# Output phase reworked: the gated FFN result is built in x_ring, and x is added by accumulating DMAs from DRAM

A Trainium2 kernel in raw Bass, reviewed for correctness before it was run.

## The reference

~~~python
import numpy as np
import jax
import jax.numpy as jnp
def _softmax(x, axis=-1):
    return jax.nn.softmax(x, axis=axis)
def _gelu(x):
    return jax.nn.gelu(x, approximate=True)
def _silu(x):
    return jax.nn.silu(x)
def _sigmoid(x):
    return jax.nn.sigmoid(x)
def _layernorm(x, axis=-1, eps=1e-05):
    m = jnp.mean(x, axis=axis, keepdims=True)
    v = jnp.var(x, axis=axis, keepdims=True)
    return (x - m) / jnp.sqrt(v + eps)
def _scatter_add(tgt, idx, src, axis=0):
    return tgt.at[idx].add(src)
def _segment_sum(src, seg, n):
    return jax.ops.segment_sum(src, seg, n)
kernel_name = 'mk_recurrent_d1_jaxref_r4_ec451e'
def setup_inputs(seed: int=0):
    np.random.seed(seed)
    _w = jnp.asarray
    def _L0_attn_setup():
        import jax, jax.numpy as jnp
        import numpy as np
        B, S, D = (4, 512, 256)
        key = jax.random.key(seed)
        kx, kq, kk, kv = jax.random.split(key, 4)
        bound = float(np.sqrt(6.0 / (D + D)))
        return {'x': jax.random.normal(kx, (B, S, D), dtype=jnp.float32), 'WQ': jax.random.uniform(kq, (D, D), jnp.float32, -bound, bound), 'WK': jax.random.uniform(kk, (D, D), jnp.float32, -bound, bound), 'WV': jax.random.uniform(kv, (D, D), jnp.float32, -bound, bound)}
    _L0_attn_in = _L0_attn_setup()
    def _L0_ffn_setup():
        import jax, jax.numpy as jnp
        import numpy as np
        E = 8
        G = 4
        LG = 2
        TOPK = 2
        ROUTE_SCALE = 1.0
        def _grouped_mm(x, w, counts):
            counts = counts.astype(jnp.int32)
            if hasattr(jax.lax, 'ragged_dot'):
                return jax.lax.ragged_dot(x, w, counts)
            offs = jnp.cumsum(counts)
            eid = jnp.searchsorted(offs, jnp.arange(x.shape[0]), side='right')
            oh = jax.nn.one_hot(eid, w.shape[0], dtype=x.dtype)
            return jnp.einsum('nd,ne,edh->nh', x, oh, w)
        key = jax.random.key(seed)
        ks = jax.random.split(key, 8)
        bs, slen, dim, hid, shid = (2, 512, 256, 128, 256)
        std = 0.02
        return {'x': jax.random.normal(ks[0], (bs, slen, dim), jnp.float32), 'w_gate': jax.random.normal(ks[1], (E, dim), jnp.float32) * std, 'w1': jax.random.normal(ks[2], (E, dim, hid), jnp.float32) * std, 'w2': jax.random.normal(ks[3], (E, hid, dim), jnp.float32) * std, 'w3': jax.random.normal(ks[4], (E, dim, hid), jnp.float32) * std, 'sw1': jax.random.normal(ks[5], (shid, dim), jnp.float32) * std, 'sw2': jax.random.normal(ks[6], (dim, shid), jnp.float32) * std, 'sw3': jax.random.normal(ks[7], (shid, dim), jnp.float32) * std, 'expert_bias': jnp.zeros((E,), jnp.float32)}
    _L0_ffn_in = _L0_ffn_setup()
    _d = {'L0_attn_x': _L0_attn_in['x'], 'L0_attn_WQ': _L0_attn_in['WQ'], 'L0_attn_WK': _L0_attn_in['WK'], 'L0_attn_WV': _L0_attn_in['WV'], 'L0_ffn_w_gate': _L0_ffn_in['w_gate'], 'L0_ffn_w1': _L0_ffn_in['w1'], 'L0_ffn_w2': _L0_ffn_in['w2'], 'L0_ffn_w3': _L0_ffn_in['w3'], 'L0_ffn_sw1': _L0_ffn_in['sw1'], 'L0_ffn_sw2': _L0_ffn_in['sw2'], 'L0_ffn_sw3': _L0_ffn_in['sw3'], 'L0_ffn_expert_bias': _L0_ffn_in['expert_bias']}
    _x0 = _d['L0_attn_x']
    _d['L0_attn_x'] = jax.random.normal(jax.random.fold_in(jax.random.key(seed), 1), (8, 512, 256), dtype=_x0.dtype)
    del _x0
    return _d
def reference(L0_attn_x, L0_attn_WQ, L0_attn_WK, L0_attn_WV, L0_ffn_w_gate, L0_ffn_w1, L0_ffn_w2, L0_ffn_w3, L0_ffn_sw1, L0_ffn_sw2, L0_ffn_sw3, L0_ffn_expert_bias):
    def _L0_attn_ref(x, WQ, WK, WV):
        import jax, jax.numpy as jnp
        import numpy as np
        B, S, D = (4, 512, 256)
        dk = WQ.shape[1]
        q = x @ WQ
        k = x @ WK
        v = x @ WV
        scores = jnp.einsum('bsd,btd->bst', q, k) / jnp.sqrt(jnp.asarray(dk, x.dtype))
        s = x.shape[1]
        causal = jnp.tril(jnp.ones((s, s), dtype=bool))
        scores = jnp.where(causal[None, :, :], scores, jnp.asarray(-jnp.inf, x.dtype))
        attention = jax.nn.softmax(scores, axis=-1)
        return jnp.einsum('bst,btd->bsd', attention, v)
    def _L0_ffn_ref(x, w_gate, w1, w2, w3, sw1, sw2, sw3, expert_bias):
        import jax, jax.numpy as jnp
        import numpy as np
        E = 8
        G = 4
        LG = 2
        TOPK = 2
        ROUTE_SCALE = 1.0
        def _grouped_mm(x, w, counts):
            counts = counts.astype(jnp.int32)
            if hasattr(jax.lax, 'ragged_dot'):
                return jax.lax.ragged_dot(x, w, counts)
            offs = jnp.cumsum(counts)
            eid = jnp.searchsorted(offs, jnp.arange(x.shape[0]), side='right')
            oh = jax.nn.one_hot(eid, w.shape[0], dtype=x.dtype)
            return jnp.einsum('nd,ne,edh->nh', x, oh, w)
        bs, slen, dim = x.shape
        xf = x.reshape(-1, dim)
        N = xf.shape[0]
        logits = xf @ w_gate.T
        scores = jax.nn.softmax(logits.astype(jnp.float32), axis=-1)
        original = scores
        s = (scores + expert_bias).reshape(N, G, E // G)
        group_scores = jax.lax.top_k(s, 2)[0].sum(-1)
        top_groups = jax.lax.top_k(group_scores, LG)[1]
        keep = jnp.zeros((N, G), bool).at[jnp.arange(N)[:, None], top_groups].set(True)
        masked = jnp.where(keep[:, :, None], s, -jnp.inf).reshape(N, E)
        topk_idx = jax.lax.top_k(masked, TOPK)[1]
        weights = (jnp.take_along_axis(original, topk_idx, axis=1) * ROUTE_SCALE).astype(x.dtype)
        counts = jnp.bincount(topk_idx.reshape(-1), length=E)
        flat_idx = topk_idx.reshape(-1)
        routed_in = xf[flat_idx]
        routed_in = (routed_in.astype(jnp.float32) * weights.reshape(-1, 1)).astype(x.dtype)
        h = jax.nn.silu(_grouped_mm(routed_in, w1, counts)) * _grouped_mm(routed_in, w3, counts)
        routed_out = _grouped_mm(h, w2, counts)
        shared = jax.nn.silu(xf @ sw1.T) * (xf @ sw3.T) @ sw2.T
        out = shared.at[flat_idx].add(routed_out)
        return out.reshape(bs, slen, dim)
    x = L0_attn_x
    xn = _layernorm(x, axis=-1)
    s = _L0_attn_ref(xn, L0_attn_WQ, L0_attn_WK, L0_attn_WV)
    g = _silu(_L0_ffn_ref(xn, L0_ffn_w_gate, L0_ffn_w1, L0_ffn_w2, L0_ffn_w3, L0_ffn_sw1, L0_ffn_sw2, L0_ffn_sw3, L0_ffn_expert_bias))
    x = x + s * g
    return x
_drawn_inputs = setup_inputs
def setup_inputs(seed=0):
    import zlib
    import numpy as np
    out = dict(_drawn_inputs(seed))
    spreads = {'L0_ffn_expert_bias': (0.0, 0.8)}
    factors = {'L0_attn_WQ': 8.0,
     'L0_attn_WK': 8.0,
     'L0_attn_WV': 8.0,
     'L0_ffn_w_gate': 8.0,
     'L0_ffn_w1': 8.0,
     'L0_ffn_w2': 8.0,
     'L0_ffn_w3': 8.0,
     'L0_ffn_sw1': 8.0,
     'L0_ffn_sw2': 8.0,
     'L0_ffn_sw3': 8.0}
    for name, (base, spread) in spreads.items():
        noise = np.random.default_rng([zlib.crc32(name.encode()), seed]).standard_normal(out[name].shape)
        drawn = base * np.exp(spread * noise) if base else spread * noise
        out[name] = jnp.asarray(drawn.astype(out[name].dtype))
    for name, factor in factors.items():
        out[name] = (out[name] * factor).astype(out[name].dtype)
    return out
~~~

## The kernel before

This version passed the check below.

Parts that the change does not touch are left out, as marked.

~~~python
from contextlib import ExitStack
import concourse.bass as bass
import concourse.mybir as mybir
F32 = mybir.dt.float32
F32R = mybir.dt.float32r
BF16 = mybir.dt.bfloat16
ALU = mybir.AluOpType
ACT = mybir.ActivationFunctionType
AX = mybir.AxisListType
P = 128
EPS = 1e-5
MASKED = -3.0e38
DROPPED = 1.0e38
def build(nc, x, WQ, WK, WV, w_gate, w1, w2, w3, sw1, sw2, sw3, expert_bias, out):
    B, S, D = x.shape
    E, _, H = w1.shape
    T = S // P
    C = D // P
    NT = B * T
    NTOK = B * S
    VG = D + E
    K = 2
    NR = NT * K
    RB = NR // B
    RG = RB // 2
    PAIRS = E * E
    G = 4
    assert S == 512 and D == 256 and H == P and E == 8 and PAIRS == 64 and RG == 4
    with ExitStack() as ctx:
        def sb(name, shape, dt=F32):
            return ctx.enter_context(nc.sbuf_tensor(name, shape, dt))
        def sem(name):
            return ctx.enter_context(nc.semaphore(name))
        bank = [ctx.enter_context(nc.psum_tensor(f"bank{i}", [P, 512], F32)) for i in range(8)]
# ... lines 35 to 62 left out
        WVG_lo = sb("WVG_lo", [P, C, VG], F32R)
        x_ring = sb("x_ring", [P, 2, T, D])
        xn = sb("xn", [P, T, D])
        probs = sb("probs", [P, 2, S])
# ... lines 67 to 75 left out
        XT, VV, QT, PT = 2 * C * S, 2 * 2 * T * VG, 2 * C * S, 2 * 2 * S
# ... lines 77 to 81 left out
        SW, HT, SS, OH, PO = 2 * 3 * C * D, 2 * C * S, 2 * RG * 2 * H, RG * P, 2 * RG * PAIRS
# ... lines 83 to 94 left out
        A_T = sb("A_T", [P, P], F32R)
        B_T = sb("B_T", [P, PAIRS])
# ... lines 97 to 99 left out
        h_full = w13_flat[:, C * S:2 * C * S].rearrange("p (c s) -> p c s", c=C)
        gate = w13_flat[:, 2 * C * S:3 * C * S].rearrange("p (t d) -> p t d", t=T)
        row_silu = w13_flat[:, 3 * C * S:4 * C * S].rearrange("p (g r d) -> p g r d", g=2, r=RG)
        w_rows = sb("w_rows", [P, NR])
# ... lines 104 to 109 left out
        RT = NT * E
# ... lines 111 to 116 left out
        rank = scratch(T * G).rearrange("p (t g) -> p t g", t=T)
        left = scratch(T * E).rearrange("p (t e) -> p t e", t=T)
        best = scratch(T * E).rearrange("p (t e) -> p t e", t=T)
        picked = scratch(T * K * E).rearrange("p (t k e) -> p t k e", t=T, k=K)
        w_picked = scratch(T * K * E).rearrange("p (t k e) -> p t k e", t=T, k=K)
        largest = scratch(T)
        e_of = sb("e_of", [P, NT, K])
        at_least = sb("at_least", [P, NT, K, E], BF16)
        ends = sb("ends", [P, E])
        at_or_past = raw_flat[:, 0:NR * (E - 1)].rearrange("p (r e) -> p r e", e=E - 1)
        g_of = raw_flat[:, 2 * RT:2 * RT + NR]
        sum_w, pair_out = raw_flat[:, 0:H], raw_flat[:, H:H + PAIRS]
        names = """x0_half0 x0_half1 w_loaded x_loaded out_stored last_stored experts_loaded
            const_part const_ready wq_turned wq_ready wk_ready m_summed m_hi_ready m_ready wvg_hi wvg_ready gate_turned
            stats_part stats_done rstd_part rstd_done centered xn0_tiles xn_done x_turned x_hi x_lo xT_copied
            v_summed v_hi v_lo logits_kept q_summed q_hi q_lo scores_done max_done exp_done
            p_turned pT_hi pT_lo pv_done inv_done attn_kept
            sw_turned sw_hi sw_ready xn8_ready tables_summed b_kept a_split a_turned a_ready
            route logits_max shifted route_exp inv_sum scored counted rows_ready
            h1_done h3_done h_silu_done h_mult_done h_hi h_lo o_done gate_done gated summed
            bc_done one_hot_done gathered rows_silu rows_hi rows_lo pair_one_hot_done accumulated0 accumulated1
            inv_part wqk_loaded sum_ready sum_turned pairs_ready last_tile_done last_gate_done last_gated last_summed bias_loaded""".split()
        s = {n: sem(n) for n in names}
        x_v = x.rearrange("b (t p) d -> b p t d", p=P)
        out_v = out.rearrange("b (t p) d -> b p t d", p=P)
        block = ctx.enter_context(nc.Block())
        LOOP1 = B - 2
        LAST_PIECES = (slice(0, 2), slice(2, 3), slice(3, 4))
        WARM_UP = 18
        ROUTE = 20
        ROUTED = 2 + ROUTE * B
        def sequence(i):
            return 0 if isinstance(i, int) and i == B - 1 else i + 1
        @block.sync
        def _(sp):
            def load_x(b, slot_b):
                sp.dma_start(x_ring[:, slot_b % 2, :, :], x_v[b, :, :, :]).then_inc(s["x_loaded"], 16)
            for half in range(2):
                t2 = slice(2 * half, 2 * half + 2)
                sp.dma_start(x_ring[:, 0, t2, :], x_v[0, :, t2, :]).then_inc(s[f"x0_half{half}"], 16)
            for n, w in enumerate((WQ, WK)):
                sp.dma_start(raw_qkv[:, n, :, :], w.rearrange("(c p) k -> p c k", p=P)).then_inc(s["wqk_loaded"], 16)
            sp.dma_start(raw_qkv[:, 2, :, :], WV.rearrange("(c p) k -> p c k", p=P)).then_inc(s["w_loaded"], 16)
            sp.dma_start(raw_gate[:, :], w_gate).then_inc(s["w_loaded"], 16)
            sp.dma_start(bias_bc[:, :], expert_bias.unsqueeze(0).to_broadcast([P, E])).then_inc(s["bias_loaded"], 16)
            load_x(1, 1)
            def copy_xT(b):
                sp.wait_ge(s["x_lo"], C * (b + 1))
                for h, dst in enumerate((xT_hi_all, xT_lo_all)):
                    sp.dma_start(dst[:, b, :, :].bitcast(F32), xT[:, h, :, :].bitcast(F32)).then_inc(s["xT_copied"], 16)
            def step(b):
                sp.wait_ge(s["xn_done"], b + 1)
                sp.wait_ge(s["x_loaded"], 16 * b + 16)
                load_x(b + 2, b)
                copy_xT(b)
            step(0)
            for n, w in enumerate((sw1, sw3, sw2)):
                sp.dma_start(raw_sw[:, n, :, :], w.rearrange("(c p) k -> p c k", p=P)).then_inc(s["experts_loaded"], 16)
            for n, w in enumerate((w1, w3)):
                sp.dma_start(w13[:, n, :, :, :], w.rearrange("e (c p) h -> p e c h", p=P)).then_inc(s["experts_loaded"], 16)
            sp.dma_start(w2_sb[:, :, :], w2.rearrange("e h d -> h e d")).then_inc(s["experts_loaded"], 16)
            with sp.Fori(1, LOOP1) as b:
                step(b)
            copy_xT(B - 2)
            copy_xT(B - 1)
            def reload_x(i):
                sp.wait_ge(s["x_loaded"], 16 * (B + i - 1))
                load_x(sequence(i), i)
            sp.wait_ge(s["xn_done"], B)
            reload_x(0)
            reload_x(1)
            def store(i):
                sp.wait_ge(s["summed"], i + 1)
                sp.dma_start(out_v[sequence(i), :, :, :], x_ring[:, i % 2, :, :]).then_inc(s["out_stored"], 16)
                sp.wait_ge(s["out_stored"], 16 * (i + 1))
            with sp.Fori(0, B - 3) as i:
                store(i)
                reload_x(i + 2)
            store(B - 3)
            reload_x(B - 1)
            store(B - 2)
            for n in (1, 0, 2):
                tiles = LAST_PIECES[n]
                if n == 0:
                    sp.wait_ge(s["summed"], B)
                else:
                    sp.wait_ge(s["last_summed"], n)
                sp.dma_start(out_v[0, :, tiles, :], x_ring[:, (B - 1) % 2, tiles, :]).then_inc(s["last_stored"], 16)
            sp.wait_ge(s["last_stored"], 16 * len(LAST_PIECES))
        @block.gpsimd
        def _(pool):
            def made(ins):
                ins.then_inc(s["const_part"], 1)
            made(nc.gpsimd.memset(ident[:, :], 0.0))
            made(nc.gpsimd.memset(causal_bf[:, :], 0.0))
            made(nc.gpsimd.memset(before[:, :, :], 1.0))
            made(nc.gpsimd.memset(neg_half[:, :], -0.5))
            made(nc.gpsimd.memset(eps[:, :], EPS))
            made(nc.gpsimd.memset(zero_bf[:, :], 0.0))
            made(nc.gpsimd.memset(ones_bf[:, :], 1.0))
            pool.wait_ge(s["const_part"], 7)
            made(nc.gpsimd.affine_select(out=ident[:, :], in_=ident[:, :], compare_op=ALU.not_equal, fill=1.0, base=0,
                                         pattern=[[-1, P]], channel_multiplier=1))
            made(nc.gpsimd.affine_select(out=causal_bf[:, :], in_=causal_bf[:, :], compare_op=ALU.is_ge, fill=MASKED,
                                         base=0, pattern=[[-1, P]], channel_multiplier=1))
            made(nc.gpsimd.affine_select(out=before[:, :, :], in_=before[:, :, :], compare_op=ALU.is_ge, fill=0.0, base=-1,
                                         pattern=[[1, G], [-1, G]], channel_multiplier=0))
            pool.wait_ge(s["const_part"], 10)
            nc.gpsimd.tensor_copy(ident_bf[:, :], ident[:, :]).then_inc(s["const_ready"], 1)
            def rstd_of(b):
                pool.wait_ge(s["stats_done"], b + 1)
                nc.gpsimd.tensor_tensor(var_eps[:, :], mv[:, :, 1], eps[:, :], ALU.add).then_inc(s["rstd_part"], 1)
                pool.wait_ge(s["rstd_part"], b + 1)
                if not isinstance(b, int) or b > 0:
                    pool.wait_ge(s["xn_done"], b)
                nc.gpsimd.tensor_tensor(rstd[:, :], var_eps[:, :], neg_half[:, :], ALU.pow).then_inc(s["rstd_done"], 1)
            def normalise(n, half):
                t2 = slice(2 * half, 2 * half + 2)
                if half == 0:
                    pool.wait_ge(s["x_turned"], C * n)
                nc.gpsimd.tensor_tensor(xn[:, t2, :], x_ring[:, n % 2, t2, :], mv[:, t2, 0:1].to_broadcast([P, 2, D]),
                                        ALU.subtract).then_inc(s["centered"], 1)
                pool.wait_ge(s["centered"], 2 * n - 3 + half)
                ins = nc.gpsimd.tensor_tensor(xn[:, t2, :], xn[:, t2, :], rstd[:, t2].unsqueeze(2).to_broadcast([P, 2, D]),
                                              ALU.mult)
                if half == 1:
                    ins.then_inc(s["xn_done"], 1)
            def iota(dst, pattern, base, mult):
                nc.gpsimd.iota(dst, pattern=pattern, base=base, channel_multiplier=mult,
                               allow_small_or_imprecise_dtypes=True).then_inc(s["const_ready"], 1)
            rstd_of(0)
# ... lines 248 to 252 left out
            def keep_logits(b):
                pool.wait_ge(s["v_lo"], T * (b + 1))
                nc.gpsimd.tensor_tensor(logits[:, bass.ds(b * T, T), :], v_ring[:, b % 2, 0, :, D:VG].bitcast(F32),
                                        v_ring[:, b % 2, 1, :, D:VG].bitcast(F32), ALU.add).then_inc(s["logits_kept"], 1)
            def shift_logits(b):
                tiles = bass.ds(b * T, T)
                pool.wait_ge(s["logits_max"], b + 1)
                nc.gpsimd.tensor_tensor(ra[:, tiles, :], logits[:, tiles, :], l_max[:, tiles].unsqueeze(2).to_broadcast([P, T, E]),
                                        ALU.subtract).then_inc(s["shifted"], 1)
            def score(b):
                tiles = bass.ds(b * T, T)
                pool.wait_ge(s["inv_sum"], b + 1)
                nc.gpsimd.tensor_tensor(rc[:, tiles, :], rb[:, tiles, :], l_inv[:, tiles].unsqueeze(2).to_broadcast([P, T, E]),
                                        ALU.mult).then_inc(s["scored"], 1)
                pool.wait_ge(s["scored"], 3 * b + 1)
                nc.gpsimd.tensor_tensor(rs[:, tiles, :], rc[:, tiles, :], bias_bc[:, :].unsqueeze(1).to_broadcast([P, T, E]),
                                        ALU.add).then_inc(s["scored"], 1)
                pool.wait_ge(s["scored"], 3 * b + 2)
                both = rs[:, tiles, :].rearrange("p t (g u) -> p t g u", u=2)
                nc.gpsimd.tensor_tensor(gs[:, tiles, :], both[:, :, :, 0], both[:, :, :, 1], ALU.add).then_inc(s["scored"], 1)
            rstd_of(1)
            keep_logits(0)
            pool.wait_ge(s["bias_loaded"], 16)
            with pool.Fori(0, LOOP1) as b:
                shift_logits(b)
                rstd_of(b + 2)
                normalise(b + 2, 0)
                normalise(b + 2, 1)
                score(b)
                keep_logits(b + 1)
            shift_logits(B - 2)
            score(B - 2)
            keep_logits(B - 1)
            shift_logits(B - 1)
            score(B - 1)
            def add_x(i):
                pool.wait_ge(s["x_loaded"], 16 * (B + i))
                pool.wait_ge(s["gated"], 2 * (i + 1))
                slot = x_ring[:, i % 2, :, :]
                nc.gpsimd.tensor_tensor(slot, slot, gate[:, :, :], ALU.add).then_inc(s["summed"], 1)
            with pool.Fori(0, B - 1) as i:
                add_x(i)
            pool.wait_ge(s["x_loaded"], 16 * (2 * B - 1))
            pool.wait_ge(s["last_gated"], 1)
            slot = x_ring[:, (B - 1) % 2, LAST_PIECES[0], :]
            nc.gpsimd.tensor_tensor(slot, slot, gate[:, LAST_PIECES[0], :], ALU.add).then_inc(s["summed"], 1)
        @block.tensor
        def _(pe):
            def mm(dst, lhsT, rhs, start, stop, **kw):
                return nc.tensor.matmul(dst, lhsT, rhs, start=start, stop=stop, skip_group_check=True, **kw)
            def split_products(dst, terms, onto=False):
                last = len(terms) - 1
                for n, (lh, ll, rh, rl) in enumerate(terms):
                    mm(dst, lh, rh, n == 0 and not onto, False)
                    mm(dst, lh, rl, False, False)
                    ins = mm(dst, ll, rh, False, n == last)
                return ins
            pe.wait_ge(s["const_part"], 7)
            for _ in range(WARM_UP):
                mm(bank[7][:, 0:D], zero_bf[:, 0:P], zero_bf[:, :], True, True)
            pe.wait_ge(s["const_ready"], 1)
            pe.wait_ge(s["wqk_loaded"], 16 * 2)
            for n in range(2):
                for kc in range(C):
                    for dc in range(C):
                        ins = nc.tensor.transpose(bank[n][:, kc * D + dc * P:kc * D + (dc + 1) * P],
                                                  raw_qkv[:, n, dc, kc * P:(kc + 1) * P], ident[:, :])
# ... lines 320 to 326 left out
            def turn_x0():
                for t in range(T):
                    if t < T - 1:
                        pe.wait_ge(s["xn0_tiles"], t + 1)
                    else:
                        pe.wait_ge(s["xn_done"], 1)
                    for c in range(C):
                        ins = nc.tensor.transpose(x_bank[c][:, t * P:(t + 1) * P], xn[:, t, c * P:(c + 1) * P], ident[:, :])
                        if t == T - 1:
                            ins.then_inc(s["x_turned"], 1)
            def turn_x(b, c):
                pe.wait_ge(s["xn_done"], b + 1)
                if not isinstance(b, int) or b > 0:
                    pe.wait_ge(s["q_lo"], C * b)
                for t in range(T):
                    ins = nc.tensor.transpose(x_bank[c][:, t * P:(t + 1) * P], xn[:, t, c * P:(c + 1) * P], ident[:, :])
                ins.then_inc(s["x_turned"], 1)
            def values(b, t):
                tok = slice(t * P, (t + 1) * P)
                dst = v_bank
                if isinstance(b, int) and b == 0:
                    dst = first_v_banks[t]
                else:
                    pe.wait_ge(s["v_lo"], T * b + t)
                if t == 0:
# ... lines 352 to 359 left out
            def scores(b, i):
                if i == 0:
                    pe.wait_ge(s["q_lo"], C * (b + 1))
                    pe.wait_ge(s["xT_copied"], 32 * (b + 1))
                if i >= 2 or not isinstance(b, int) or b > 0:
                    pe.wait_ge(s["exp_done"], T * b + i - 1)
                n = (i + 1) * P
# ... lines 367 to 371 left out
            def turn_probs(b, i):
                pe.wait_ge(s["exp_done"], T * b + i + 1)
                if i >= 2 or not isinstance(b, int) or b > 0:
                    pe.wait_ge(s["pT_lo"], T * b + i - 1)
                for j in range(i + 1):
# ... lines 377 to 429 left out
            def turn_sw(n):
                if n == 0:
                    pe.wait_ge(s["experts_loaded"], 16 * 6)
                pe.wait_ge(*((s["q_lo"], C * B) if n < 2 else (s["v_lo"], T * B)))
                for kc in range(C):
                    for dc in range(C):
# ... lines 436 to 474 left out
            def routed_out():
                mm(o_bank[:, 0:D], zero_bf[:, 0:P], zero_bf[:, :], True, False)
                pe.wait_ge(s["pairs_ready"], 1)
                for g in range(E):
                    mm(o_bank[0:8, 0:D], pair_out[:, g * 8:(g + 1) * 8], w2_sb[:, g, :], False, False)
            def out_tile(t, dst, onto=False):
                tok = slice(t * P, (t + 1) * P)
                return split_products(dst, [(hT[:, 0, c, tok], hT[:, 1, c, tok], swT[:, 0, 2, c, :], swT[:, 1, 2, c, :])
                                            for c in range(C)], onto=onto)
            def shared_out(i, half):
                if half == 0:
                    pe.wait_ge(s["h_lo"], C * (i + 1))
                if half == 1 or not isinstance(i, int) or 0 < i < B - 1:
                    pe.wait_ge(s["gate_done"], 2 * i + half)
                for u in range(2):
                    ins = out_tile(2 * half + u, o_bank[:, u * D:(u + 1) * D], onto=isinstance(i, int) and i == B - 1 and u == 0)
# ... lines 491 to 538 left out
            mm(acc_bank[0:PAIRS, 0:2 * H], zero_bf[:, 0:PAIRS], zero_bf[:, 0:2 * H], True, True)
            def step2(i):
                hidden(i, 0, 0, h1_bank, "h1_done")
                hidden(i, 0, 1, h3_bank, "h3_done")
# ... lines 543 to 568 left out
            accumulate(i, 1)
            pe.wait_ge(s["sum_ready"], 1)
            nc.tensor.transpose(bc_bank[:, 0:PAIRS], sum_w[0:PAIRS, :], ident[0:PAIRS, 0:PAIRS]).then_inc(s["sum_turned"], 1)
            pe.wait_ge(s["gate_done"], 2 * i)
            routed_out()
            shared_out(i, 0)
            pe.wait_ge(s["rows_silu"], RB * B)
            for t, dst in ((2, g_bank), (3, bc_bank)):
                out_tile(t, dst[:, 0:D]).then_inc(s["last_tile_done"], 1)
        @block.scalar
        def _(act):
# ... lines 580 to 663 left out
            step(0)
            with act.Fori(1, LOOP1) as b:
                step(b)
            step(B - 2)
# ... lines 668 to 693 left out
            copy(A_stack, x_bank[0][:, 0:P]).then_inc(s["a_ready"], 1)
            h1_bank, h3_bank, o_bank, bc_bank, g_bank, acc_bank = bank[0:2], bank[2:4], bank[4], bank[5], bank[6], bank[7]
            def silu_hidden(i, hc):
                act.wait_ge(s["h1_done"], C * i + hc + 1)
                if not isinstance(i, int) or i > 0:
                    act.wait_ge(s["h_mult_done"], C * i + hc - (C - 1))
                nc.scalar.activation(h_silu[:, hc, :], h1_bank[hc][:, :], ACT.Silu).then_inc(s["h_silu_done"], 1)
            def h_high(i, hc):
                act.wait_ge(s["h_mult_done"], C * i + hc + 1)
                if not isinstance(i, int) or i > 0:
                    act.wait_ge(s["o_done"], 2 * i)
                copy(hT[:, 0, hc, :], h_full[:, hc, :]).then_inc(s["h_hi"], 1)
            def silu_rows(i, g):
                act.wait_ge(s["route"], ROUTED)
                act.wait_ge(s["gathered"], 2 * i + g + 1)
                if not isinstance(i, int) or i > 0:
                    act.wait_ge(s["rows_lo"], 2 * i + g - 1)
                for j in range(RG):
                    r = g * RG + j
                    nc.scalar.activation(row_silu[:, g, j, :], g_bank[:, j * H:(j + 1) * H], ACT.Silu,
                                         scale=w_rows[:, bass.ds(i * RB + r, 1)]).then_inc(s["rows_silu"], 1)
            def rows_high(i, g):
                act.wait_ge(s["rows_silu"], RB * i + RG * (g + 1))
                if not isinstance(i, int) or i > 0:
                    act.wait_ge(s[f"accumulated{g}"], i)
                for j in range(RG):
                    weight = w_rows[:, :].rearrange("p (t k) -> p t k", k=K)[:, bass.ds(i * T + (g * RG + j) // K, 1), j % K]
                    ins = copy(silu_split[:, g, j, 0, :], row_silu[:, g, j, :], scale=weight)
                ins.then_inc(s["rows_hi"], 1)
            def silu_out(i, half):
                act.wait_ge(s["o_done"], 2 * i + half + 1)
                if not isinstance(i, int) or i > 0:
                    act.wait_ge(s["summed"], i)
                nc.scalar.activation(gate[:, 2 * half:2 * half + 2, :].rearrange("p t d -> p (t d)"), o_bank[:, :],
                                     ACT.Silu).then_inc(s["gate_done"], 1)
            silu_hidden(0, 0)
            h_high(0, 0)
            silu_rows(0, 0)
            silu_hidden(0, 1)
            rows_high(0, 0)
            silu_rows(0, 1)
            h_high(0, 1)
            rows_high(0, 1)
            def step2(i):
                silu_hidden(i, 0)
                silu_out(i - 1, 0)
                silu_rows(i, 0)
                rows_high(i, 0)
                silu_hidden(i, 1)
                silu_rows(i, 1)
                silu_out(i - 1, 1)
                h_high(i, 0)
                h_high(i, 1)
                rows_high(i, 1)
            with act.Fori(1, B - 1) as i:
                step2(i)
            i = B - 1
            silu_hidden(i, 0)
            silu_rows(i, 0)
            rows_high(i, 0)
            silu_rows(i, 1)
            silu_out(i - 1, 0)
            rows_high(i, 1)
            silu_hidden(i, 1)
            silu_out(i - 1, 1)
            h_high(i, 0)
            h_high(i, 1)
            silu_out(i, 0)
            for t, src in ((2, g_bank), (3, bc_bank)):
                act.wait_ge(s["last_tile_done"], t - 1)
                nc.scalar.activation(gate[:, t, :], src[:, 0:D], ACT.Silu).then_inc(s["last_gate_done"], 1)
        @block.vector
        def _(dve):
            sc_bank, pt_bank, pv_bank, v_bank, x_bank = bank[0:2], bank[2:4], bank[4], bank[5], bank[6:8]
            first_v_banks = [bank[5], bank[4], bank[2], bank[3]]
            def low(dst, src, high):
                return nc.vector.tensor_tensor(dst, src, high.bitcast(F32), ALU.subtract)
            def stats(b, t):
                if isinstance(b, int) and b == 0:
                    dve.wait_ge(s[f"x0_half{t // 2}"], 16)
                elif t == 0:
                    dve.wait_ge(s["x_loaded"], 16 * (b + 1) - 16)
                if t == T - 1 and (not isinstance(b, int) or b > 2):
                    dve.wait_ge(s["centered"], 2 * b - 4)
                ins = nc.vector.bn_stats(bn[:, t, :], x_ring[:, b % 2, t, :])
                if t == T - 1:
                    ins.then_inc(s["stats_part"], 1)
            def mean_var(b):
                dve.wait_ge(s["const_ready"], 1)
                dve.wait_ge(s["stats_part"], b + 1)
                if not isinstance(b, int) or b > 0:
                    dve.wait_ge(s["rstd_part"], b)
                for t in range(T):
                    ins = nc.vector.bn_aggr(mv[:, t, :], bn[:, t, :])
                ins.then_inc(s["stats_done"], 1)
            def scale_x(b, t):
                if t == 0:
                    dve.wait_ge(s["rstd_done"], b + 1)
                    if b > 0:
                        dve.wait_ge(s["x_turned"], C * b)
                ins = nc.vector.tensor_scalar(xn[:, t, :], x_ring[:, b, t, :], mv[:, t, 0:1], rstd[:, t:t + 1],
                                              ALU.subtract, ALU.mult)
                if t == T - 1:
                    ins.then_inc(s["xn_done"], 1)
                elif b == 0:
                    ins.then_inc(s["xn0_tiles"], 1)
            def x_low(b, c):
                dve.wait_ge(s["x_hi"], C * b + c + 1)
                low(xT[:, 1, c, :], x_bank[c][:, :], xT[:, 0, c, :]).then_inc(s["x_lo"], 1)
            def v_low(b, t):
                src = first_v_banks[t] if isinstance(b, int) and b == 0 else v_bank
                dve.wait_ge(s["v_hi"], T * b + t + 1)
                low(v_ring[:, b % 2, 1, t, :], src[:, 0:VG], v_ring[:, b % 2, 0, t, :]).then_inc(s["v_lo"], 1)
# ... lines 807 to 817 left out
            def invert(b, i):
                dve.wait_ge(s["exp_done"], T * b + i + 1)
                if not isinstance(b, int) or b > 0:
                    dve.wait_ge(s["attn_kept"], T * b + i + 1 - T)
                nc.vector.reciprocal(row_inv[:, i:i + 1], row_sum[:, i:i + 1]).then_inc(s["inv_done"], 1)
# ... lines 823 to 826 left out
            def logits_sum(b):
                dve.wait_ge(s["route_exp"], b + 1)
                tiles = bass.ds(b * T, T)
                nc.vector.tensor_reduce(l_sum[:, tiles], rb[:, tiles, :], AX.X, ALU.add).then_inc(s["inv_part"], 1)
            def logits_inv(b):
                dve.wait_ge(s["inv_part"], b + 1)
                tiles = bass.ds(b * T, T)
                nc.vector.reciprocal(l_inv[:, tiles], l_sum[:, tiles]).then_inc(s["inv_sum"], 1)
# ... lines 835 to 889 left out
            dve.wait_ge(s["route"], 1)
            nc.vector.tensor_tensor(pair_of_partition[:, :], partition[:, :], upper[:, :], ALU.add).then_inc(s["route"], 1)
            x_low(0, 0)
            x_low(0, 1)
# ... lines 894 to 989 left out
            nc.vector.tensor_tensor(xn8[:, :, :], xT_hi_all[:, 0, :, 0:8].bitcast(F32), xT_lo_all[:, 0, :, 0:8].bitcast(F32),
                                    ALU.add).then_inc(s["xn8_ready"], 1)
            also(2)
            invert(b, 0)
# ... lines 994 to 1026 left out
            dve.wait_ge(s["counted"], 1)
            nc.vector.tensor_reduce(ends[:, :], bank[5][:, 0:P].rearrange("p (r e) -> p e r", e=E), AX.X, ALU.add
                                    ).then_inc(s["route"], 1)
            dve.wait_ge(s["route"], ROUTED + 1)
            nc.vector.tensor_tensor(at_or_past, row_id[:, :, :].rearrange("p t k -> p (t k)").unsqueeze(2).to_broadcast([P, NR, E - 1]),
                                    ends[:, 0:E - 1].unsqueeze(1).to_broadcast([P, NR, E - 1]), ALU.is_ge).then_inc(s["route"], 1)
            dve.wait_ge(s["route"], ROUTED + 2)
            nc.vector.tensor_reduce(g_of, at_or_past, AX.X, ALU.add).then_inc(s["route"], 1)
            dve.wait_ge(s["route"], ROUTED + 3)
            nc.vector.scalar_tensor_tensor(out=pair_rows[:, :], in0=g_of, scalar=float(E),
                                           in1=e_of[:, :, :].rearrange("p t k -> p (t k)"),
                                           op0=ALU.mult, op1=ALU.add).then_inc(s["rows_ready"], 1)
            h1_bank, h3_bank, o_bank, bc_bank, g_bank, acc_bank = bank[0:2], bank[2:4], bank[4], bank[5], bank[6], bank[7]
            def pair_one_hots(i, g):
                if not isinstance(i, int) or i > 0:
                    dve.wait_ge(s[f"accumulated{g}"], i)
                elif g == 0:
                    dve.wait_ge(s["rows_ready"], 1)
                nc.vector.tensor_tensor(pair_one_hot[:, g, :, :], iota_pair[:, :].unsqueeze(1).to_broadcast([P, RG, PAIRS]),
                                        pair_rows[:, bass.ds(i * RB + g * RG, RG)].unsqueeze(2).to_broadcast([P, RG, PAIRS]),
                                        ALU.is_equal).then_inc(s["pair_one_hot_done"], 1)
            def one_hot(i, g):
                dve.wait_ge(s["bc_done"], 2 * i + g + 1)
                if not isinstance(i, int) or i > 0:
                    dve.wait_ge(s["gathered"], 2 * i + g - 1)
                nc.vector.tensor_scalar(one_hot_T[:, g, :], bc_bank[:, :], pair_of_partition[:, 0:1], None,
                                        ALU.is_equal).then_inc(s["one_hot_done"], 1)
            def h_mult(i, hc):
                dve.wait_ge(s["h_silu_done"], C * i + hc + 1)
                dve.wait_ge(s["h3_done"], C * i + hc + 1)
                if not isinstance(i, int) or i > 0:
                    dve.wait_ge(s["h_lo"], C * i + hc + 1 - C)
                nc.vector.tensor_tensor(h_full[:, hc, :], h3_bank[hc][:, :], h_silu[:, hc, :], ALU.mult).then_inc(s["h_mult_done"], 1)
            def h_low(i, hc):
                dve.wait_ge(s["h_hi"], C * i + hc + 1)
                low(hT[:, 1, hc, :], h_full[:, hc, :], hT[:, 0, hc, :]).then_inc(s["h_lo"], 1)
            def rows_low(i, g):
                dve.wait_ge(s["rows_hi"], 2 * i + g + 1)
                for j in range(RG):
                    ins = nc.vector.scalar_tensor_tensor(out=silu_split[:, g, j, 1, :], in0=row_silu[:, g, j, :],
                                                         scalar=w_rows[:, bass.ds(i * RB + g * RG + j, 1)],
                                                         in1=silu_split[:, g, j, 0, :].bitcast(F32),
                                                         op0=ALU.mult, op1=ALU.subtract)
                ins.then_inc(s["rows_lo"], 1)
            def gate_attn(i, half):
                dve.wait_ge(s["gate_done"], 2 * i + half + 1)
                b = sequence(i)
                g2 = gate[:, 2 * half:2 * half + 2, :]
                return nc.vector.tensor_tensor(g2, g2, attn_all[:, bass.ds(b * T + 2 * half, 2), :], ALU.mult)
            pair_one_hots(0, 0)
            h_mult(0, 0)
            one_hot(0, 0)
            one_hot(0, 1)
            h_low(0, 0)
            dve.wait_ge(s["tables_summed"], 8)
            nc.vector.tensor_copy(B_T[:, :], bank[7][:, 0:PAIRS]).then_inc(s["b_kept"], 1)
            h_mult(0, 1)
            rows_low(0, 0)
            h_low(0, 1)
            pair_one_hots(0, 1)
            def step2(i):
                one_hot(i, 0)
                rows_low(i - 1, 1)
                gate_attn(i - 1, 0).then_inc(s["gated"], 1)
                one_hot(i, 1)
                h_mult(i, 0)
                pair_one_hots(i, 0)
                rows_low(i, 0)
                h_mult(i, 1)
# ... lines 1096 to 1098 left out
                h_low(i, 1)
            with dve.Fori(1, B - 1) as i:
                step2(i)
            i = B - 1
            one_hot(i, 0)
            pair_one_hots(i, 0)
            rows_low(i - 1, 1)
            one_hot(i, 1)
            h_mult(i, 0)
            pair_one_hots(i, 1)
            rows_low(i, 0)
            gate_attn(i - 1, 0).then_inc(s["gated"], 1)
            rows_low(i, 1)
            h_mult(i, 1)
            dve.wait_ge(s["accumulated0"], B)
            dve.wait_ge(s["accumulated1"], B)
            nc.vector.tensor_reduce(sum_w[0:PAIRS, :], acc_bank[0:PAIRS, 0:2 * H].rearrange("p (h d) -> p d h", h=2),
                                    AX.X, ALU.add).then_inc(s["sum_ready"], 1)
            dve.wait_ge(s["sum_turned"], 1)
            nc.vector.tensor_tensor(pair_out, bc_bank[:, 0:PAIRS], B_T[:, :], ALU.mult).then_inc(s["pairs_ready"], 1)
            gate_attn(i - 1, 1).then_inc(s["gated"], 1)
            h_low(i, 0)
            h_low(i, 1)
            dve.wait_ge(s["x_loaded"], 16 * (2 * B - 1))
            def times_attn(n):
                tiles = LAST_PIECES[n]
                if n == 0:
                    dve.wait_ge(s["gate_done"], 2 * i + 1)
                else:
                    dve.wait_ge(s["last_gate_done"], n)
                nc.vector.tensor_tensor(gate[:, tiles, :], gate[:, tiles, :], attn_all[:, tiles, :], ALU.mult).then_inc(s["last_gated"], 1)
            def plus_x(n):
                tiles = LAST_PIECES[n]
                slot = x_ring[:, i % 2, tiles, :]
                dve.wait_ge(s["last_gated"], n + 1)
                nc.vector.tensor_tensor(slot, slot, gate[:, tiles, :], ALU.add).then_inc(s["last_summed"], 1)
            times_attn(0)
            times_attn(1)
            plus_x(1)
            times_attn(2)
            plus_x(2)
NAMES = ["L0_attn_x", "L0_attn_WQ", "L0_attn_WK", "L0_attn_WV", "L0_ffn_w_gate", "L0_ffn_w1", "L0_ffn_w2", "L0_ffn_w3",
         "L0_ffn_sw1", "L0_ffn_sw2", "L0_ffn_sw3", "L0_ffn_expert_bias"]
def kernel(**inputs):
    import numpy as np
    import concourse.bacc as bacc
    from concourse.bass_utils import run_bass_kernel_spmd
    nc = bacc.Bacc("TRN2", target_bir_lowering=False, num_devices=1)
    arrays, args = {}, []
    for name in NAMES:
        a = np.ascontiguousarray(inputs[name])
        arrays[f"in_{name}"] = a
        args.append(nc.dram_tensor(f"in_{name}", a.shape, mybir.dt.from_np(a.dtype), kind="ExternalInput").ap())
    out = nc.dram_tensor("out", inputs["L0_attn_x"].shape, F32, kind="ExternalOutput").ap()
# ... lines 1153 to 1156 left out
~~~

## The change

The output phase stops reloading x into SBUF and adding it on GpSimd. SiLU now writes its result straight into the free slot of `x_ring`, VectorE multiplies it by attention in place, and an accumulating DMA adds x from DRAM before the slot is stored. This removes the reload and the full-tile GpSimd add from each trip and lets two batches be in their output stage at once. Only the last batch keeps the `gate` buffer and the split finish, with its own semaphore `last_added`.

~~~diff
--- before.py
+++ after.py
@@ -134,9 +134,9 @@
             sw_turned sw_hi sw_ready xn8_ready tables_summed b_kept a_split a_turned a_ready
             route logits_max shifted route_exp inv_sum scored counted rows_ready
             h1_done h3_done h_silu_done h_mult_done h_hi h_lo o_done gate_done gated summed
             bc_done one_hot_done gathered rows_silu rows_hi rows_lo pair_one_hot_done accumulated0 accumulated1
-            inv_part wqk_loaded sum_ready sum_turned pairs_ready last_tile_done last_gate_done last_gated last_summed bias_loaded""".split()
+            inv_part wqk_loaded sum_ready sum_turned pairs_ready last_tile_done last_gate_done last_gated last_added last_summed bias_loaded""".split()
         s = {n: sem(n) for n in names}
         x_v = x.rearrange("b (t p) d -> b p t d", p=P)
         out_v = out.rearrange("b (t p) d -> b p t d", p=P)
         block = ctx.enter_context(nc.Block())
@@ -178,31 +178,24 @@
             with sp.Fori(1, LOOP1) as b:
                 step(b)
             copy_xT(B - 2)
             copy_xT(B - 1)
-            def reload_x(i):
-                sp.wait_ge(s["x_loaded"], 16 * (B + i - 1))
-                load_x(sequence(i), i)
-            sp.wait_ge(s["xn_done"], B)
-            reload_x(0)
-            reload_x(1)
             def store(i):
-                sp.wait_ge(s["summed"], i + 1)
+                sp.wait_ge(s["summed"], 16 * (i + 1))
                 sp.dma_start(out_v[sequence(i), :, :, :], x_ring[:, i % 2, :, :]).then_inc(s["out_stored"], 16)
-                sp.wait_ge(s["out_stored"], 16 * (i + 1))
-            with sp.Fori(0, B - 3) as i:
+            with sp.Fori(0, B - 2) as i:
                 store(i)
-                reload_x(i + 2)
-            store(B - 3)
-            reload_x(B - 1)
+            sp.wait_ge(s["out_stored"], 16 * (B - 2))
+            load_x(sequence(B - 1), B - 1)
             store(B - 2)
             for n in (1, 0, 2):
                 tiles = LAST_PIECES[n]
                 if n == 0:
-                    sp.wait_ge(s["summed"], B)
+                    sp.wait_ge(s["last_added"], 1)
                 else:
                     sp.wait_ge(s["last_summed"], n)
                 sp.dma_start(out_v[0, :, tiles, :], x_ring[:, (B - 1) % 2, tiles, :]).then_inc(s["last_stored"], 16)
+            sp.wait_ge(s["out_stored"], 16 * (B - 1))
             sp.wait_ge(s["last_stored"], 16 * len(LAST_PIECES))
         @block.gpsimd
         def _(pool):
             def made(ins):
@@ -285,18 +278,16 @@
             keep_logits(B - 1)
             shift_logits(B - 1)
             score(B - 1)
             def add_x(i):
-                pool.wait_ge(s["x_loaded"], 16 * (B + i))
                 pool.wait_ge(s["gated"], 2 * (i + 1))
-                slot = x_ring[:, i % 2, :, :]
-                nc.gpsimd.tensor_tensor(slot, slot, gate[:, :, :], ALU.add).then_inc(s["summed"], 1)
-            with pool.Fori(0, B - 1) as i:
+                pool.dma_start(x_ring[:, i % 2, :, :], x_v[sequence(i), :, :, :], accum_op=ALU.add).then_inc(s["summed"], 16)
+            for i in range(B - 1):
                 add_x(i)
-            pool.wait_ge(s["x_loaded"], 16 * (2 * B - 1))
+            pool.wait_ge(s["x_loaded"], 16 * B)
             pool.wait_ge(s["last_gated"], 1)
             slot = x_ring[:, (B - 1) % 2, LAST_PIECES[0], :]
-            nc.gpsimd.tensor_tensor(slot, slot, gate[:, LAST_PIECES[0], :], ALU.add).then_inc(s["summed"], 1)
+            nc.gpsimd.tensor_tensor(slot, slot, gate[:, LAST_PIECES[0], :], ALU.add).then_inc(s["last_added"], 1)
         @block.tensor
         def _(pe):
             def mm(dst, lhsT, rhs, start, stop, **kw):
                 return nc.tensor.matmul(dst, lhsT, rhs, start=start, stop=stop, skip_group_check=True, **kw)
@@ -721,11 +712,14 @@
                     ins = copy(silu_split[:, g, j, 0, :], row_silu[:, g, j, :], scale=weight)
                 ins.then_inc(s["rows_hi"], 1)
             def silu_out(i, half):
                 act.wait_ge(s["o_done"], 2 * i + half + 1)
-                if not isinstance(i, int) or i > 0:
-                    act.wait_ge(s["summed"], i)
-                nc.scalar.activation(gate[:, 2 * half:2 * half + 2, :].rearrange("p t d -> p (t d)"), o_bank[:, :],
+                if isinstance(i, int) and i < 2:
+                    act.wait_ge(s["xn_done"], B - 1 + i)
+                elif not isinstance(i, int) or i < B - 1:
+                    act.wait_ge(s["out_stored"], 16 * (i - 1))
+                to = gate if isinstance(i, int) and i == B - 1 else x_ring[:, i % 2, :, :]
+                nc.scalar.activation(to[:, 2 * half:2 * half + 2, :].rearrange("p t d -> p (t d)"), o_bank[:, :],
                                      ACT.Silu).then_inc(s["gate_done"], 1)
             silu_hidden(0, 0)
             h_high(0, 0)
             silu_rows(0, 0)
@@ -744,9 +738,11 @@
                 silu_out(i - 1, 1)
                 h_high(i, 0)
                 h_high(i, 1)
                 rows_high(i, 1)
-            with act.Fori(1, B - 1) as i:
+            step2(1)
+            step2(2)
+            with act.Fori(3, B - 1) as i:
                 step2(i)
             i = B - 1
             silu_hidden(i, 0)
             silu_rows(i, 0)
@@ -1070,9 +1066,9 @@
                 ins.then_inc(s["rows_lo"], 1)
             def gate_attn(i, half):
                 dve.wait_ge(s["gate_done"], 2 * i + half + 1)
                 b = sequence(i)
-                g2 = gate[:, 2 * half:2 * half + 2, :]
+                g2 = x_ring[:, i % 2, 2 * half:2 * half + 2, :]
                 return nc.vector.tensor_tensor(g2, g2, attn_all[:, bass.ds(b * T + 2 * half, 2), :], ALU.mult)
             pair_one_hots(0, 0)
             h_mult(0, 0)
             one_hot(0, 0)
@@ -1118,9 +1114,9 @@
             nc.vector.tensor_tensor(pair_out, bc_bank[:, 0:PAIRS], B_T[:, :], ALU.mult).then_inc(s["pairs_ready"], 1)
             gate_attn(i - 1, 1).then_inc(s["gated"], 1)
             h_low(i, 0)
             h_low(i, 1)
-            dve.wait_ge(s["x_loaded"], 16 * (2 * B - 1))
+            dve.wait_ge(s["x_loaded"], 16 * B)
             def times_attn(n):
                 tiles = LAST_PIECES[n]
                 if n == 0:
                     dve.wait_ge(s["gate_done"], 2 * i + 1)
~~~

## The check

The check is the build for the chip, then a run in the instruction-level simulator with its race detector on. The run must end, and the outputs must be finite and agree with the reference within bounds. The ways it can end:

A. it passes
B. a data race: two accesses to the same memory (SBUF, PSUM or DRAM) that nothing orders, a PSUM bank conflict among them
C. a semaphore race: a wait that different increments can meet, or an increment or clear that is not ordered with a wait and can change what the wait sees
D. deadlock or hang: instructions wait on each other for ever, whether the build finds the cycle, the simulator stops, or the run times out
E. NaN or inf turns up in an output or on the way
F. wrong values: finite, but they differ from the reference by more than the check allows
G. a read of memory that was never written or still holds another tile's data, or an access out of bounds
H. the build refuses the kernel: no space, an operand or instruction that the hardware rules do not allow, or a check of the builder such as low-precision accumulation
I. the chip stops the program with an error

## The review, before the run

**Slots of x_ring, safe by data flow.** B = 8, so slot 0 last held batch 6 and slot 1 batch 7.
- `silu_out(0)` waits `xn_done` 7 and `silu_out(1)` waits 8. These cover the last reads by bn_stats and by normalisation.
- For i = 2..6 the wait is `out_stored` 16*(i-1), meaning stores 0..i-2, and store i-2 is the last user of slot i%2.
- In place: ACT to DVE goes through `gate_done`, and DVE to the DMA through `gated` 2*(i+1).
- The final load into slot 1 follows `sp.wait_ge(s["out_stored"], 16 * (B - 2))`. Store 6 has not been issued then, so 96 really means all six stores.

**Totals.**
- `summed`: 7 DMAs give 112, and store(6) waits 112.
- `x_loaded`: batches 1..7 plus one reload give 128, and both waiters ask for 16*B = 128.
- `out_stored` ends at 112, which is the final wait.
- `last_added` is 1 for 1, and `last_stored` is 48.

**Deadlock.** ACT in trip i waits on store i-3, whose inputs DVE finished in an earlier trip. The reload needs only store 5. No cycle was found.

**Operands.**
- The accumulate is issued from GpSimd, as the Trainium skill's DMA page requires. Both sides are fp32, with no cast.
- Runtime `i % 2` indexing of `x_ring` was already in use.
- `step2(1)` and `step2(2)` as Python ints pass the existing `isinstance` tests. `Fori(3, B - 1)` covers 3..6.
- `gate` is written before its last-batch readers, and no earlier trip touches it now.
- The fp32 sum has the same two terms as before.

**Least trusted: `summed` and `out_stored`, now shared by DMAs that may overlap.** `summed` used to be incremented by in-order GpSimd instructions. Now `add_x` does `.then_inc(s["summed"], 16)` on a DMA, and Pool does not wait for one before issuing the next.

Is add_x(0) ordered before add_x(1)? add_x(1) needs `gated` 4, hence `gate_done` 4, hence silu_out(1), which waits only for `xn_done` 8. Nothing on that path waits for add_x(0) to complete.

For later trips silu_out(i+1) waits `out_stored` 16*i, so store i-1 and add_x(i-1) are done, but not add_x(i). Two accumulates can therefore always be in flight.

SP's `sp.wait_ge(s["summed"], 16 * (i + 1))` wants 16 for store(0). The Trainium skill's DMA page says the 16 are separate per-engine increments, and that two in-flight DMAs sharing one semaphore can satisfy a wait before the first has landed. Fifteen from add_x(0) and one from add_x(1) also make 16. Store(0) could then read slot 0 before x is fully added.

`out_stored` has the same shape. `store` lost its trailing `sp.wait_ge(s["out_stored"], 16 * (i + 1))`. ACT's silu_out(2) waits for 16, meaning store(0), but store(1) needs only `summed` 32 and may be in flight too. A mixed count would let ACT overwrite slot 0 while store(0) still reads it.

The old code avoided this throughout. `reload_x` waited for the previous `x_loaded` count before issuing another load, and `step` did likewise. `turn_sw` waits for all 16*6 even though it needs only the first three loads. Those waits are not all needed for data; they keep each DMA count unambiguous.

In simulated time the transfers will probably finish well apart, so values would likely be right. A detector that goes by ordering should still object. The way to pass is that it treats DMAs of one queue as completing in order.

Chances: A 24%, B 9%, C 59%, D 2%, E 0.5%, F 2%, G 0.5%, H 2.5%, I 0.5%.

Forecast: C.

## The result

The version failed with a semaphore race.

~~~text
SemaphoreRace: Pool (I-346) increments semaphore 171:summed from 16 to 32 and is not ordered after SP (I-3198)'s wait for it >= 16, which can be met by Pool (I-344) (incremented it to 16) and also by this update: on hardware the wait may pass after either.
~~~

## The repair

A later version passed the same check. Against the failing version:

~~~diff
--- before.py
+++ after.py
@@ -120,26 +120,26 @@
         picked = scratch(T * K * E).rearrange("p (t k e) -> p t k e", t=T, k=K)
         w_picked = scratch(T * K * E).rearrange("p (t k e) -> p t k e", t=T, k=K)
         largest = scratch(T)
         e_of = sb("e_of", [P, NT, K])
         at_least = sb("at_least", [P, NT, K, E], BF16)
         ends = sb("ends", [P, E])
         at_or_past = raw_flat[:, 0:NR * (E - 1)].rearrange("p (r e) -> p r e", e=E - 1)
         g_of = raw_flat[:, 2 * RT:2 * RT + NR]
         sum_w, pair_out = raw_flat[:, 0:H], raw_flat[:, H:H + PAIRS]
-        names = """x0_half0 x0_half1 w_loaded x_loaded out_stored last_stored experts_loaded
+        names = """x0_half0 x0_half1 w_loaded x_loaded out_stored0 out_stored1 last_stored experts_loaded
             const_part const_ready wq_turned wq_ready wk_ready m_summed m_hi_ready m_ready wvg_hi wvg_ready gate_turned
             stats_part stats_done rstd_part rstd_done centered xn0_tiles xn_done x_turned x_hi x_lo xT_copied
             v_summed v_hi v_lo logits_kept q_summed q_hi q_lo scores_done max_done exp_done
             p_turned pT_hi pT_lo pv_done inv_done attn_kept
             sw_turned sw_hi sw_ready xn8_ready tables_summed b_kept a_split a_turned a_ready
             route logits_max shifted route_exp inv_sum scored counted rows_ready
-            h1_done h3_done h_silu_done h_mult_done h_hi h_lo o_done gate_done gated summed
+            h1_done h3_done h_silu_done h_mult_done h_hi h_lo o_done gate_done gated summed0 summed1
             bc_done one_hot_done gathered rows_silu rows_hi rows_lo pair_one_hot_done accumulated0 accumulated1
             inv_part wqk_loaded sum_ready sum_turned pairs_ready last_tile_done last_gate_done last_gated last_added last_summed bias_loaded""".split()
         s = {n: sem(n) for n in names}
         x_v = x.rearrange("b (t p) d -> b p t d", p=P)
         out_v = out.rearrange("b (t p) d -> b p t d", p=P)
         block = ctx.enter_context(nc.Block())
         LOOP1 = B - 2
         LAST_PIECES = (slice(0, 2), slice(2, 3), slice(3, 4))
         WARM_UP = 18
@@ -174,33 +174,33 @@
                 sp.dma_start(raw_sw[:, n, :, :], w.rearrange("(c p) k -> p c k", p=P)).then_inc(s["experts_loaded"], 16)
             for n, w in enumerate((w1, w3)):
                 sp.dma_start(w13[:, n, :, :, :], w.rearrange("e (c p) h -> p e c h", p=P)).then_inc(s["experts_loaded"], 16)
             sp.dma_start(w2_sb[:, :, :], w2.rearrange("e h d -> h e d")).then_inc(s["experts_loaded"], 16)
             with sp.Fori(1, LOOP1) as b:
                 step(b)
             copy_xT(B - 2)
             copy_xT(B - 1)
             def store(i):
-                sp.wait_ge(s["summed"], 16 * (i + 1))
-                sp.dma_start(out_v[sequence(i), :, :, :], x_ring[:, i % 2, :, :]).then_inc(s["out_stored"], 16)
-            with sp.Fori(0, B - 2) as i:
+                sp.wait_ge(s[f"summed{i % 2}"], 16 * (i // 2 + 1))
+                sp.dma_start(out_v[sequence(i), :, :, :], x_ring[:, i % 2, :, :]).then_inc(s[f"out_stored{i % 2}"], 16)
+            for i in range(B - 2):
                 store(i)
-            sp.wait_ge(s["out_stored"], 16 * (B - 2))
+            sp.wait_ge(s["out_stored1"], 16 * (B // 2 - 1))
             load_x(sequence(B - 1), B - 1)
             store(B - 2)
             for n in (1, 0, 2):
                 tiles = LAST_PIECES[n]
                 if n == 0:
                     sp.wait_ge(s["last_added"], 1)
                 else:
                     sp.wait_ge(s["last_summed"], n)
                 sp.dma_start(out_v[0, :, tiles, :], x_ring[:, (B - 1) % 2, tiles, :]).then_inc(s["last_stored"], 16)
-            sp.wait_ge(s["out_stored"], 16 * (B - 1))
+            sp.wait_ge(s["out_stored0"], 16 * (B // 2))
             sp.wait_ge(s["last_stored"], 16 * len(LAST_PIECES))
         @block.gpsimd
         def _(pool):
             def made(ins):
                 ins.then_inc(s["const_part"], 1)
             made(nc.gpsimd.memset(ident[:, :], 0.0))
             made(nc.gpsimd.memset(causal_bf[:, :], 0.0))
             made(nc.gpsimd.memset(before[:, :, :], 1.0))
             made(nc.gpsimd.memset(neg_half[:, :], -0.5))
@@ -274,19 +274,19 @@
                 score(b)
                 keep_logits(b + 1)
             shift_logits(B - 2)
             score(B - 2)
             keep_logits(B - 1)
             shift_logits(B - 1)
             score(B - 1)
             def add_x(i):
                 pool.wait_ge(s["gated"], 2 * (i + 1))
-                pool.dma_start(x_ring[:, i % 2, :, :], x_v[sequence(i), :, :, :], accum_op=ALU.add).then_inc(s["summed"], 16)
+                pool.dma_start(x_ring[:, i % 2, :, :], x_v[sequence(i), :, :, :], accum_op=ALU.add).then_inc(s[f"summed{i % 2}"], 16)
             for i in range(B - 1):
                 add_x(i)
             pool.wait_ge(s["x_loaded"], 16 * B)
             pool.wait_ge(s["last_gated"], 1)
             slot = x_ring[:, (B - 1) % 2, LAST_PIECES[0], :]
             nc.gpsimd.tensor_tensor(slot, slot, gate[:, LAST_PIECES[0], :], ALU.add).then_inc(s["last_added"], 1)
         @block.tensor
         def _(pe):
             def mm(dst, lhsT, rhs, start, stop, **kw):
@@ -709,21 +709,21 @@
                     act.wait_ge(s[f"accumulated{g}"], i)
                 for j in range(RG):
                     weight = w_rows[:, :].rearrange("p (t k) -> p t k", k=K)[:, bass.ds(i * T + (g * RG + j) // K, 1), j % K]
                     ins = copy(silu_split[:, g, j, 0, :], row_silu[:, g, j, :], scale=weight)
                 ins.then_inc(s["rows_hi"], 1)
             def silu_out(i, half):
                 act.wait_ge(s["o_done"], 2 * i + half + 1)
                 if isinstance(i, int) and i < 2:
                     act.wait_ge(s["xn_done"], B - 1 + i)
-                elif not isinstance(i, int) or i < B - 1:
-                    act.wait_ge(s["out_stored"], 16 * (i - 1))
-                to = gate if isinstance(i, int) and i == B - 1 else x_ring[:, i % 2, :, :]
+                elif i < B - 1:
+                    act.wait_ge(s[f"out_stored{i % 2}"], 16 * (i // 2))
+                to = gate if i == B - 1 else x_ring[:, i % 2, :, :]
                 nc.scalar.activation(to[:, 2 * half:2 * half + 2, :].rearrange("p t d -> p (t d)"), o_bank[:, :],
                                      ACT.Silu).then_inc(s["gate_done"], 1)
             silu_hidden(0, 0)
             h_high(0, 0)
             silu_rows(0, 0)
             silu_hidden(0, 1)
             rows_high(0, 0)
             silu_rows(0, 1)
             h_high(0, 1)
@@ -733,21 +733,19 @@
                 silu_out(i - 1, 0)
                 silu_rows(i, 0)
                 rows_high(i, 0)
                 silu_hidden(i, 1)
                 silu_rows(i, 1)
                 silu_out(i - 1, 1)
                 h_high(i, 0)
                 h_high(i, 1)
                 rows_high(i, 1)
-            step2(1)
-            step2(2)
-            with act.Fori(3, B - 1) as i:
+            for i in range(1, B - 1):
                 step2(i)
             i = B - 1
             silu_hidden(i, 0)
             silu_rows(i, 0)
             rows_high(i, 0)
             silu_rows(i, 1)
             silu_out(i - 1, 0)
             rows_high(i, 1)
             silu_hidden(i, 1)
~~~

## Why

The fault is a DMA completion semaphore shared by two DMAs that can be in flight together. The changed line is `pool.dma_start(x_ring[:, i % 2, :, :], x_v[sequence(i), :, :, :], accum_op=ALU.add).then_inc(s["summed"], 16)`. The wait it meets is `sp.wait_ge(s["summed"], 16 * (i + 1))` in `store`.

**Reading the message.** The Pool loop is unrolled, so the first two `summed` increments are add_x(0), from 0 to 16, and add_x(1), from 16 to 32. These are Pool I-344 and I-346. A wait for 16 is the wait of `store(0)`, which is SP I-3198.

**Why nothing orders them.** add_x(1) needs `gated` 4. That needs `gate_done` 4, so both halves of silu_out(1). Besides `o_done`, for i < 2 that function waits only for `xn_done` B - 1 + i, which is 8 for i = 1. No link in this chain passes through SP's wait, nor through the completion of add_x(0). A DMA's 16 is made of separate engine increments, so 15 from add_x(0) and one from add_x(1) also make 16.

**Why the version before passed.** There `summed` rose by 1 from GpSimd instructions. silu_out(1) waited `summed` 1, so add_x(1) could not even start before add_x(0) had finished. SP's wait for 1 was not on that path either, but the two increments were ordered between themselves.

**`out_stored` has the same shape.** `store` lost its trailing `sp.wait_ge(s["out_stored"], 16 * (i + 1))`. silu_out(2) waits for 16, meaning store(0). store(1) needs add_x(1) and therefore silu_out(1), but not silu_out(2), so it can be in flight as well. The message names `summed` only. Whether `out_stored` would have been reported next was not run.

**The repair.** It gives each ring slot its own pair: `summed0`, `summed1`, `out_stored0`, `out_stored1`.

- `summed0` goes from 16 to 32 at add_x(2). That needs `gated` 6, hence silu_out(2), which waits `out_stored0` 16, hence store(0), which SP issues after its wait on `summed0`. The increment now comes after the wait.
- `out_stored0` goes from 16 to 32 at store(2). That needs add_x(2), hence both halves of silu_out(2), which already passed their waits for 16.
- The same chain holds for slot 1 and for later trips.

The totals agree. `summed0` ends at 64 (trips 0, 2, 4, 6) and store(6) waits 64. `summed1` ends at 48 and store(5) waits 48. The reload into slot 1 waits `out_stored1` 48, which is stores 1, 3 and 5. SP's closing wait on `out_stored0` is for 64.

This is a cure and not a silencing. Each of these four semaphores has at most one DMA in flight, so a full count can only mean that DMA has landed. Two batches can still overlap.

Turning SP's `store` loop and ACT's `step2` loop from `Fori` into Python ranges makes names such as `f"summed{i % 2}"` possible, and lets `silu_out` drop two of its `isinstance` tests. Those edits order nothing by themselves.

The evidence does not settle whether the failing run's values were right, or the checker's exact rule for increments that are ordered between themselves.

## On a chip

It could do harm: the Trainium skill's page "DMA: Bandwidth & Descriptors" says each DMA engine posts its own +1 and that two in-flight DMAs sharing a semaphore were seen on trn2 to pass a wait while data was still stale. Here `store(0)` could write rows to DRAM before x is added, and through `out_stored` ACT could overwrite a slot that is still being stored. How often the two transfers overlap on a chip was not run.

## The review in hindsight

The forecast was right, and so was the place. The deciding step was asking "Is add_x(0) ordered before add_x(1)?" and following `gated` 4 back to `xn_done` 8, then adding 15 and 1 to reach store(0)'s 16. The tool reported that pair.

The main flaw is in the opening section. That section, headed as safe, reads the wait on `out_stored` 16*(i-1) as "meaning stores 0..i-2". The later paragraph shows that the count cannot carry this meaning, because store(1) may contribute to the 16 that silu_out(2) waits for. The slot-reuse argument should have been held open until the semaphore's count was shown to be unambiguous.

The remark that the old code avoided this "throughout" also went further than the lines quoted. For `summed`, the stronger comparison was that the old silu_out(1) waited for add_x(0). The words "waits only for `xn_done` 8" also leave out silu_out(1)'s wait on `o_done`, which does not change the conclusion.

## What to carry to other kernels

When an addition or copy moves from a compute engine to a DMA, re-examine every wait on its semaphore, since a DMA's 16 arrives in parts and a second DMA in flight can supply some of them. For each pair of successive DMAs on one semaphore, trace whether the second can start before the wait for the first has passed. If it can, consider a semaphore for each slot, and make the same trace again on each of them. Matching totals do not show this.
